# A change to a kernel

A Trainium2 kernel in raw Bass. Each change is traced through the code before it is run; then its result is given, and at the end why.

## The inputs

The reference program's inputs, by name, type and shape:

~~~text
x: float32 [64, 64, 1024]
cond_512: float32 [64, 128]
L0_cond_weights: float32 [4, 64, 64, 3]
L0_cond_biases: float32 [4, 64]
L0_cond_mod_w: float32 [4, 64, 128]
L0_cond_mod_b: float32 [4, 64]
L0_attn_Lambda_ri: float32 [64, 2]
L0_attn_p_ri: float32 [64, 2]
L0_attn_q_ri: float32 [64, 2]
L0_attn_Vc_ri: float32 [64, 64, 2]
L0_attn_Ct_ri: float32 [1, 64, 2]
L0_attn_Bp: float32 [64, 1]
L0_attn_D: float32 [1]
L0_attn_log_step: float32 [1]
L0_cond2_weights: float32 [4, 64, 64, 3]
L0_cond2_biases: float32 [4, 64]
L0_cond2_mod_w: float32 [4, 64, 128]
L0_cond2_mod_b: float32 [4, 64]
L0_ffn_W_base: float32 [1024, 1024]
L0_ffn_b_base: float32 [1024]
L0_ffn_W_router: float32 [8, 1024]
L0_ffn_A: float32 [8, 16, 1024]
L0_ffn_B: float32 [8, 1024, 16]
~~~

## The kernel

This version passes the check below. Parts that the changes do not touch are left out, as marked.

~~~python
import itertools
from contextlib import ExitStack
import numpy as np
import concourse.bass as bass
from concourse import mybir
F32 = mybir.dt.float32
FR = mybir.dt.float32r
I32 = mybir.dt.int32
U32 = mybir.dt.uint32
ALU = mybir.AluOpType
ACT = mybir.ActivationFunctionType
AX = mybir.AxisListType
B, C, L = 64, 64, 1024
# ... lines 14 to 16 left out
TILES = B // 2
LAST = 2 * TILES - 1
# ... lines 19 to 33 left out
DOWN = [b / 8 for b in BLUR]
PAD = 256
BOTH = [sum(UP[i] * DOWN[j - i] for i in range(4) if 0 <= j - i < 4) for j in range(7)]
TAPS = 5
EB = 32
APW = 516
# ... lines 40 to 45 stand in the diff
HALF = (LOW, HIGH)
ALL = slice(0, P)
def constants():
    k = np.arange(L)
    om = np.exp(-2j * np.pi * k / L)
    om[L // 2] = -1.0
# ... lines 52 to 60 left out
    return {
# ... lines 62 to 68 left out
        "c_blur": np.repeat(np.array([[[BOTH[2 * d - p - k] if 0 <= 2 * d - p - k < 7 else 0.0 for d in range(TAPS)]
                                       for k in range(KW)] for p in range(2)], f).reshape(2, KW * TAPS), C, axis=0),
    }
def layouts(v):
    a = {}
    x = v["x"].reshape(TILES, 2, C, H, 2)
    a["x_ph"] = x.transpose(0, 4, 2, 1, 3).reshape(TILES, P, 2, H)
    a["x_row"] = x.transpose(0, 1, 2, 4, 3).reshape(TILES, P, 2, H)
# ... lines 77 to 123 left out
def build(nc, d, out):
    with ExitStack() as ctx:
        def sb(name, shape, dt=F32, c=ctx):
            return c.enter_context(nc.sbuf_tensor(name, shape, dt))
        def sem(name):
            return ctx.enter_context(nc.semaphore(name))
        sh = Shared()
        sh.psum = [ctx.enter_context(nc.psum_tensor(f"psum{i}", [P, 2, 512], F32)) for i in range(4)]
        sh.kpad = nc.dram_tensor("kpad", [1, PAD + L], F32, kind="Internal").ap()
        sh.x1d = nc.dram_tensor("x1d", [TILES, P, 2, H], F32, kind="Internal").ap()
# ... lines 134 to 139 left out
        sh.r_h = sb("r_h", [P, 2, TAPS, C], FR)
        sh.r_l = sb("r_l", [P, 2, TAPS, C], FR)
# ... lines 142 to 146 left out
        sh.tabs = sb("tabs", [P, 2, NTAB, B])
# ... lines 148 to 188 left out
def edge_pairs():
    return ((LOW, 0, slice(2, 7, 2), LOW, slice(0, 3)), (LOW, 1, slice(0, 5, 2), LOW, slice(1, 4)),
# ... lines 191 to 200 left out
        ins = nc.gpsimd.tensor_copy(sh.xe[to, :, s, k], xg[frm, :, s, i])
# ... lines 202 to 211 left out
        ins = nc.scalar.activation(sh.xe[to, :, s, k], xg[frm, :, s, i], ACT.Copy)
# ... lines 213 to 216 left out
        ins = nc.tensor.matmul(bank[:, 0:EB * 10], sh.m0f[:, e // 2, q, :], sh.xe[:, :, :, 2 * q:2 * q + 5],
                               start=q == 0, stop=q == 1)
# ... lines 219 to 222 left out
        ins = nc.tensor.matmul(bank[:, 0:EB * 8], sh.em1[:, e // 2, q, :], sh.ae[:, :, :, q:q + 4], start=q == 0, stop=q == 1)
# ... lines 224 to 227 left out
        ins = nc.tensor.matmul(bank[LOW, 0:EB * 12], sh.em2[:, e // 2, q, :],
                               view(flat4(sh.de), q, (18, EB), (11, 2), (1, 6)), start=q == 0, stop=q == 1)
# ... lines 230 to 233 left out
        ins = nc.tensor.matmul(bank[LOW, 0:EB * 4], sh.em3[:, e // 2, q, :], sh.ee[:, :, :, q:q + 2], start=q == 0, stop=q == 2)
# ... lines 235 to 251 left out
def edge_ve0(nc, ve, sh, e, bank):
    V, c, g = nc.vector, e // 2, EB * (e % 2)
# ... lines 254 to 259 left out
    V.tensor_copy(sh.apadf[HIGH, :, 2], prod[HIGH, :, 1, 4]).then_inc(sh.pad_ready, 1)
    edge_link(ve, sh, V.tensor_tensor(sh.ae[:, :, :, :], prod, edge_tab(sh, e, T_B1, 5), ALU.add))
    V.memset(sh.ae[HIGH, :, 0, 0:1], 0.0)
    V.memset(sh.ae[LOW, :, 1, 4:5], 0.0).then_inc(sh.edge_a, 1)
def edge_pads(nc, eng, sh, e):
# ... lines 265 to 269 left out
    pool.tensor_tensor(sh.apad_l[:, c, g:g + EB, :], sh.apadf[:, :, :], sh.apad_h[:, c, g:g + EB, :].bitcast(F32),
                       ALU.subtract).then_inc(sh.apad_ready, 1)
def edge_pads_first(nc, ve, sh):
    V = nc.vector
# ... lines 274 to 276 left out
    V.tensor_tensor(sh.apad_l[:, 0, 0:EB, :], sh.apadf[:, :, :], sh.apad_h[:, 0, 0:EB, :].bitcast(F32),
                    ALU.subtract).then_inc(sh.apad_ready, 1)
def edge_double_first(nc, act, sh, bank):
    act.wait_ge(sh.edge_first, 1)
    for half, shift in ((LOW, 0), (HIGH, 1)):
# ... lines 282 to 287 left out
    V, g = nc.vector, EB * (e % 2)
# ... lines 289 to 293 left out
    ins = V.tensor_tensor(corner, corner, sh.tabs[:, e // 2, T_C0:T_C0 + 2, g:g + EB].rearrange("p s b -> p b s"), ALU.add)
# ... lines 295 to 298 left out
    for half, shift in ((LOW, 0), (HIGH, 1)):
# ... lines 300 to 304 left out
    V = nc.vector
# ... lines 306 to 308 left out
    for half, odd in ((LOW, 0), (HIGH, 1)):
        ins = V.tensor_tensor(view(flat4(sh.ee), 1, (8, EB), (3, 2), (1, 3), rows=half), prod[:, :, :, odd:6:2],
                              edge_tab(sh, e, T_B3, 3, LOW), ALU.add)
    ins.then_inc(sh.edge_mid, 1)
def edge_ve3(nc, ve, sh, e, bank):
    V, c, g = nc.vector, e // 2, EB * (e % 2)
    ve.wait_ge(sh.pe_edge, 4 * e + 4)
    prod = bank[LOW, 0:EB * 4].rearrange("p (b s n) -> p b s n", s=2, n=2)
    edge_link(ve, sh, V.tensor_tensor(prod, prod, edge_tab(sh, e, T_S4, 2, LOW), ALU.mult))
    for half, odd in ((LOW, 1), (HIGH, 0)):
        ins = V.tensor_scalar(sh.vfix[half, c, g:g + EB, :], prod[:, :, :, odd], sh.vec[LOW, 1, c, 3:4], None, ALU.add)
    ins.then_inc(sh.vfix_ready, 1)
def program(nc, d, out, sb, sem, sh):
    psum, ident, m0f, m0_h, m0_l, cm_h, cm_l, w3T = sh.psum, sh.ident, sh.m0f, sh.m0_h, sh.m0_l, sh.cm_h, sh.cm_l, sh.w3T
    tabs, iota8, vec = sh.tabs, sh.iota8, sh.vec
    r_h, r_l, x1w = sh.r_h, sh.r_l, sh.x1w
# ... lines 325 to 350 left out
    c1_h = sb("c1_h", [P, 3, 2, C], FR)
    c1_l = sb("c1_l", [P, 3, 2, C], FR)
# ... lines 353 to 367 left out
    with ExitStack() as early:
# ... lines 369 to 400 left out
        r_f = tb("r_f", [P, 2, TAPS, C])
        r_t = tb("r_t", [P, 2, TAPS, C])
        blurc = tb("blurc", [P, KW, TAPS])
# ... lines 404 to 426 left out
    r_terms, r_sum, r_hi, r_lo = sem("r_terms"), sem("r_sum"), sem("r_hi"), sem("r_lo")
# ... lines 428 to 449 left out
    in_hi, in_lo = sem("in_hi"), sem("in_lo")
    l0_done, a_hi, a_lo, a_pad = sem("l0_done"), sem("a_hi"), sem("a_lo"), sem("a_pad")
    a_odd, as_sum, as_hi, as_lo = sem("a_odd"), sem("as_sum"), sem("as_hi"), sem("as_lo")
    x1w_in = sem("x1w_in")
    y1_hi, y1_lo, step1_done, c1_hi, c1_lo = sem("y1_hi"), sem("y1_lo"), sem("step1_done"), sem("c1_hi"), sem("c1_lo")
    step2_done, blur = sem("step2_done"), sem("blur")
# ... lines 456 to 461 stand in the diff
    s4_tail, x1_tail = sem("s4_tail"), sem("x1_tail")
    xo_ready, pe_gate, gate_step, act_exp = sem("xo_ready"), sem("pe_gate"), sem("gate_step"), sem("act_exp")
    hw_ready, pe_hwT, hwT_hi, hwT_lo = sem("hw_ready"), sem("pe_hwT"), sem("hwT_hi"), sem("hwT_lo")
    pe_out, out_ready, out_part = sem("pe_out"), sem("out_ready"), sem("out_part")
    bt_in, bt_hi, bt_lo, bbase_in = sem("bt_in"), sem("bt_hi"), sem("bt_lo"), sem("bbase_in")
    ps_step, ps_p = psum[0][:, 0, :], psum[0][:, 1, :]
    ps_q = psum[1]
    ps_taps = ps_step[:, 0:6 * C].rearrange("p (n b c) -> p n b c", n=3, b=2)
# ... lines 470 to 477 left out
    def at(g, n=1, i=0):
        return n * g + i + 1
    def here(*tiles_):
        return all(0 <= g <= LAST for g in tiles_)
    def place(g):
        return g // TILES, g % TILES
    def one(t):
        return slice(t, t + 1)
    def batch(t, b):
        return slice(2 * t + b, 2 * t + b + 1)
# ... lines 488 to 494 left out
    def turn_is(i, *which):
        return i in which
    def by_thirds(k):
        return k >= TILES - 2
    def parts(k, m):
        return TILES - 2 + 3 * (k - TILES + 2) + m + 1
    def style(i, stage):
        return i == STYLE_TURN + stage
    def group(g):
        return g // (TILES // 2) if g % (TILES // 2) == 0 else None
    ps_late = ps_q[:, 1, :]
    ps_style, ps_demod = (ps_step, ps_late), (ps_p, ps_late)
# ... lines 507 to 510 left out
    def fold(buf, sums):
        slots, tasks = iter(range(8)), []
        for to, half, terms in sums:
            spare = [buf[half, P * n:P * n + P].rearrange("p (c o) -> p c o", c=2) for n in itertools.islice(slots, len(terms) - 1)]
            tasks.append((to, [(w, f, at_) for (w, f), at_ in zip(terms, [to] + spare)]))
        return tasks
    def fold1():
        return fold(xr[:, :, :].rearrange("p q n -> p (q n)"),
                    [(sh.em1[hs, :, q, HALF[p]], hs,
                      [(w1[hs, :, k, :], UP[2 * o + 1 - p + k]) for k in range(KW) if 0 <= 2 * o + 1 - p + k < 4])
                     for hs, q, o in ((LOW, 0, 0), (HIGH, 0, -1), (LOW, 1, 1)) for p in range(2)])
    def fold3():
        return fold(xo[:, :],
                    [(sh.em3[HALF[i % 2], :, i // 2, :], HALF[i % 2],
                      [(w3T[HALF[i % 2], :, k, :], DOWN[i - k]) for k in range(KW) if 0 <= i - k < 4]) for i in range(6)])
    def edges(i, stage):
# ... lines 527 to 532 stand in the diff
        return here(g) and place(g)[0] == 1
    def chunk(i):
        return 0 <= i - CHUNK_TURN < CHUNKS
    def blurred(engine, queue, c):
        queue.wait_ge(w3_in, 32)
        for k, to in enumerate((r_f[:, c, :, :], r_t[:, 0, :, :], r_t[:, 1, :, :])):
            engine.tensor_tensor(to, w3T[:, c, k, :].unsqueeze(1).to_broadcast([P, TAPS, C]),
                                 blurc[:, k, :].unsqueeze(2).to_broadcast([P, TAPS, C]), ALU.mult).then_inc(r_terms, 1)
# ... lines 541 to 545 left out
    with nc.Block() as block:
        @block.sync
        def _(sp):
# ... lines 549 to 573 left out
            def body(i):
                if first(i - 2):
                    _, t = place(i - 2)
# ... lines 577 to 580 left out
                if second(i - 2):
                    _, t = place(i - 2)
                    row = P * t
                    if turn_is(i - 2, LAST):
# ... lines 585 to 587 left out
                    else:
                        if turn_is(i - 2, LAST - 1):
# ... lines 590 to 593 left out
                if here(i + 2) and not turn_is(i, -2):
                    s, t = place(i + 2)
# ... lines 596 to 598 left out
                if second(i - 1):
                    _, t = place(i - 1)
                    if t == 0:
                        sp.wait_ge(x1_out, 32 * TILES)
# ... lines 603 to 607 left out
                if turn_is(i, 0):
                    to_dram()
                if here(i + 1):
                    sp.wait_ge(blur, at(i + 1))
                    if not here(i):
                        sp.wait_ge(pads_ready, 1)
                    if here(i):
                        sp.wait_ge(vs_lo, at(i))
                    for b in range(2):
                        for half_, o in ((LOW, 0), (HIGH, C)):
                            sp.dma_start(vm_ff[half_, b, o:o + 7 * C],
                                         vv[HALF[b], :, :].rearrange("p k c -> p (k c)")).then_inc(vm_in[b], 16)
                if first(i - 1):
                    _, t = place(i - 1)
# ... lines 622 to 624 left out
                if turn_is(i, -1):
                    later_loads()
                if turn_is(i, 0):
# ... lines 628 to 633 left out
                if turn_is(i, TILES):
                    sp.wait_ge(s_lo, TILES)
                    sp.dma_start(xo[:, :], d["ffn_B"]).then_inc(bt_in, 16)
                if second(i - 1):
                    _, t = place(i - 1)
# ... lines 639 to 646 left out
            def ends(g):
                sp.wait_ge(x1_out, 32 * (TILES // 2 if g == 0 else TILES))
# ... lines 649 to 654 left out
            sp.wait_ge(out_done, 16 * (TILES - 1) + 16 * len(sums))
        @block.gpsimd
        def _(pool):
            G = nc.gpsimd
            G.memset(zero[:, :], 0.0).then_inc(zero_set, 1)
            G.memset(flat4(sh.xe), 0.0)
            G.memset(flat4(sh.de), 0.0)
            G.memset(flat4(sh.ee), 0.0)
            G.memset(flat4(sh.em1), 0.0).then_inc(sh.edge_pads, 1)
            for t in (xs_h, xs_l):
                G.memset(t[:, :, 0:1].bitcast(F32), 0.0)
            for o in (0, 7 * C):
                G.memset(vm_ff[:, :, o:o + C], 0.0)
            for t in (as_h, as_l):
                ins = G.memset(t[:, :, Q:Q + 1].bitcast(F32), 0.0)
            ins.then_inc(pads_ready, 1)
            pool.wait_ge(pads_ready, 1)
            def squares(c):
                pool.wait_ge(wT1_in if c else wT_in, 16)
                w = wT[:, c, :, :, :].rearrange("p l k o -> p (l k o)")
                G.tensor_tensor(wsq[:, c, :, :, :].rearrange("p l k o -> p (l k o)"), w, w, ALU.mult).then_inc(wsq_step, 1)
            def square_sums(c):
                pool.wait_ge(wsq_step, 2 * c + 1)
                G.tensor_tensor(wsq[:, c, :, 0, :], wsq[:, c, :, 0, :], wsq[:, c, :, 1, :], ALU.add).then_inc(wsq_step, 1)
            def square_sums_end(c):
                pool.wait_ge(wsq_step, 2 * c + 2)
                for h in range(2):
                    ins = G.tensor_tensor(wsqT[:, c, :, h, :], wsq[:, c, :, 0, :], wsq[:, c, :, 2, :], ALU.add)
                ins.then_inc(wsqT_ready, 1)
            def summed(c):
                return w1[LOW, c, :, :], wT[:, c, 2, :, :], wT[:, c, 3, :, :]
            def tap_sums(c):
                pool.wait_ge(fold_in, 32)
                for l, s in enumerate(summed(c)):
                    for h in range(2):
                        ins = G.tensor_tensor(wsum[:, l, c, h, :], s[:, 0, :], s[:, 1, :], ALU.add)
                ins.then_inc(wsum_step, 1)
            def tap_sums_end(c):
                pool.wait_ge(wsum_step, 2 * c + 1)
                for l, s in enumerate(summed(c)):
                    for h in range(2):
                        ins = G.tensor_tensor(wsum[:, l, c, h, :], wsum[:, l, c, h, :], s[:, 2, :], ALU.add)
                ins.then_inc(wsum_step, 1)
            def mats_low(c):
                pool.wait_ge(mats_hi, 2 * c + 1)
                G.tensor_tensor(cm_l[:, c, :, :], cmf[:, c, :, :], cm_h[:, c, :, :].bitcast(F32), ALU.subtract)\
                    .then_inc(mats_lo, 1)
# ... lines 702 to 707 stand in the diff
            blurred(G, pool, 0)
            tap_sums(0)
            tap_sums_end(0)
            mats_low(0)
            r_low(0)
            pool.wait_ge(mats_hi, 2)
            G.tensor_tensor(m0_l[:, :, :, :], m0f[:, :, :, :], m0_h[:, :, :, :].bitcast(F32), ALU.subtract).then_inc(mats_lo, 1)
            def folded(n, tasks):
                pool.wait_ge(em_first, n)
                pool.wait_ge(in_lo, 1)
                for r in range(1, KW):
                    for to, terms in tasks:
                        if r < len(terms):
                            ins = G.tensor_tensor(to, to, terms[r][2], ALU.add)
# ... lines 722 to 725 left out
            def combined(g):
                pool.wait_ge(pair_out, at(g, 2, 1))
                pool.wait_ge(third_out, at(g, 2, 1))
                G.tensor_tensor(v3[:, :, 1:H:2], v3[:, :, 1:H:2], by_odd, ALU.subtract).then_inc(v3_odd, 1)
                pool.wait_ge(v3_odd, at(g, 2, 0))
                G.tensor_tensor(v3[:, :, 1:H - 1:2], v3[:, :, 1:H - 1:2], v3[:, :, 2:H:2], ALU.subtract).then_inc(v3_odd, 1)
                pool.wait_ge(v3_odd, at(g, 2, 1))
                G.tensor_tensor(v3[:, :, 0:H:2], v3[:, :, 0:H:2], by_odd, ALU.add).then_inc(v3_val, 1)
            def sum_low(g):
                pool.wait_ge(s_hi, at(g))
                G.tensor_tensor(s_l[:, :, :].rearrange("m j (b c) -> m j b c", b=2), s_sum,
                                s_h[:, :, :].rearrange("m j (b c) -> m j b c", b=2).bitcast(F32), ALU.subtract).then_inc(s_lo, 1)
            def pair_sums(g):
                pool.wait_ge(vm_lo, at(g, 2, 1))
                G.tensor_tensor(vs_f, vm_f[:, :, :, 0, :], vm_f[:, :, :, 1, :], ALU.add).then_inc(vs_sum, 1)
            def pair_sums_low(g):
# ... lines 742 to 744 left out
                G.tensor_tensor(vs_l[:, :, :, :], vs_f, vs_h[:, :, :, :].bitcast(F32), ALU.subtract)\
                    .then_inc(vs_lo, 1)
            def inputs(g):
                pool.wait_ge(in_hi, at(g))
                G.tensor_tensor(xs_l[:, :, 1:H + 1], xin[:, :, :], xs_h[:, :, 1:H + 1].bitcast(F32), ALU.subtract).then_inc(in_lo, 1)
            def column_sums_low(g):
                pool.wait_ge(as_hi, at(g))
                G.tensor_tensor(as_l[:, :, 0:Q], a_f[:, :, :], as_h[:, :, 0:Q].bitcast(F32), ALU.subtract)\
                    .then_inc(as_lo, 1)
            def body(i):
                if here(i):
# ... lines 756 to 758 left out
                if here(i):
                    combined(i)
                if second(i - 1):
                    _, t = place(i - 1)
                    pool.wait_ge(bbase_in, 16 * (t + 1))
                    pool.wait_ge(x1r_in, 32 * (t + 1))
                    G.tensor_tensor(xo[:, :].rearrange("p (n q) -> p n q", q=2), xr[:, :, :].rearrange("p q n -> p n q"),
                                    xo[:, :].rearrange("p (n q) -> p n q", q=2), ALU.add).then_inc(xo_ready, 1)
                if any(edges(i, n) for n in (2, 3)) or 2 <= i <= 6:
                    pool.wait_ge(v3_val, at(i))
                    if second(i - 1):
                        pool.wait_ge(xo_ready, place(i - 1)[1] + 1)
                for half in range(2):
                    for e in edges(i, 2 + half):
                        edge_lay(nc, pool, sh, e, half)
                for e in edges(i, 4):
                    edge_pads(nc, pool, sh, e)
                if turn_is(i, 2):
                    squares(1)
                if turn_is(i, 3):
                    square_sums(1)
                    mats_low(1)
                if turn_is(i, 4):
                    square_sums_end(1)
                if turn_is(i, 5):
                    tap_sums(1)
                if turn_is(i, 6):
# ... lines 786 to 791 stand in the diff
                    inputs(1)
                    column_sums_low(0)
                    pair_sums(0)
                else:
                    if here(i + 1):
                        pair_sums(i + 1)
                        column_sums_low(i + 1)
                    if here(i + 2):
# ... lines 800 to 802 left out
        def _(act):
            A = nc.scalar.activation
# ... lines 805 to 815 left out
            def roots_of(c):
                act.wait_ge(var_ready, c + 1)
                A(dema[:, c, :, :], demt[:, c, :, :], ACT.Sqrt).then_inc(root_ready, 1)
            def mats_high(c):
                act.wait_ge(cm1_in if c else cm_in, 16)
                A(cm_h[:, c, :, :], cmf[:, c, :, :], ACT.Copy).then_inc(mats_hi, 1)
            def terms_of(tasks):
                for to, terms in tasks:
                    for w, f, place_ in terms:
                        ins = A(place_, w, ACT.Copy, scale=f)
                ins.then_inc(em_first, 1)
            def rate_times_roots():
                act.wait_ge(rate_ready, 1)
                act.wait_ge(roots_in, 16)
                A(den, roots[:, 0:2, :], ACT.Copy, scale=stp[:, 4:5]).then_inc(rate_out, 1)
            def toeplitz():
                act.wait_ge(pe_toep, 1)
                act.wait_ge(kcol_pad, 1)
                A(kcol[:, 1:L + 1].rearrange("p (a b) -> p a b", a=2), ps_toep, ACT.Copy).then_inc(kcol_ready, 1)
                act.wait_ge(kcol_ready, 1)
                for r in range(2):
                    ins = A(sh.tail_h[:, r, :, :], tail(r), ACT.Copy)
                ins.then_inc(tail_hi, 1)
                A(toep_h[:, 0, :], kcol[:, 1:L + 1:2], ACT.Copy).then_inc(toep_hi, 1)
            def toeplitz_differences():
                act.wait_ge(tdif_ready, 1)
                A(toep_h[:, 1:3, :], tdif[:, :, :], ACT.Copy).then_inc(toep_hi, 1)
            def r_high(c):
                act.wait_ge(r_sum, 2 * c + 2)
                A(r_h[:, c, :, :], r_f[:, c, :, :], ACT.Copy).then_inc(r_hi, 1)
            loads()
            act.wait_ge(zero_set, 1)
            A(warm[:, :], zero[0:1, 0:1], ACT.Sqrt)
            mats_high(0)
            roots_of(0)
            rate_times_roots()
# ... lines 852 to 855 left out
            def pairs_high():
                act.wait_ge(m0_in, 16)
                A(m0_h[:, :, :, :], m0f[:, :, :, :], ACT.Copy).then_inc(mats_hi, 1)
            def tab(c, t, b, i):
                return tabs[:, c, i, batch(t, b)]
            def scaled1(g):
                c, t = place(g)
# ... lines 863 to 865 left out
                for b in range(2):
                    ins = A(y1_h[:, :, b, :], x1w[:, c, :, :], ACT.Copy, scale=tab(c, t, b, T_S2))
                ins.then_inc(y1_hi, 1)
            def composed1(g):
                c, t = place(g)
                act.wait_ge(step1_done, at(g))
                for b in range(2):
                    ins = A(c1_h[:, :, b, :], ps_taps[:, :, b, :], ACT.Copy, scale=tab(c, t, b, T_S3))
                ins.then_inc(c1_hi, 1)
            def composed2(g):
                for b in range(2):
# ... lines 877 to 879 left out
                    A(vm_h[:, b, :], vm_ff[:, b, :], ACT.Copy).then_inc(vm_hi, 1)
            def column_sums(g):
                act.wait_ge(as_sum, at(g))
                A(as_h[:, :, 0:Q], a_f[:, :, :], ACT.Copy).then_inc(as_hi, 1)
            def pair_sums(g):
                act.wait_ge(vs_sum, at(g))
                A(vs_h[:, :, :, :], vs_f, ACT.Copy).then_inc(vs_hi, 1)
            def inputs(g):
                c, t = place(g)
                act.wait_ge(xin_in, 16 * (g + 1))
                for b in range(2):
                    ins = A(xin[:, b, :], xin[:, b, :], ACT.Copy, scale=tab(c, t, b, T_IN))
                ins.then_inc(in_scaled, 1)
            def inputs_high(g):
                act.wait_ge(in_scaled, at(g))
                A(xs_h[:, :, 1:H + 1], xin[:, :, :], ACT.Copy).then_inc(in_hi, 1)
            def layer0(g):
                c, t = place(g)
                for b in range(2):
# ... lines 899 to 901 left out
                    if b == 0 and group(g) is not None:
                        act.wait_ge(sh.apad_ready, group(g) + 1)
                    A(a_f[:, b, 0:1], sh.apad_h[:, c, batch(t, b), 1].bitcast(F32), ACT.Identity,
                      bias=sh.apad_l[:, c, batch(t, b), 1].bitcast(F32))
                    A(a_f[:, b, 1:Q], ps_x[:, b, 2:H:2], ACT.Copy, scale=tab(c, t, b, T_S1)).then_inc(a_odd, 1)
                    A(by_parity(a_h, b), ps_x[:, b, :].rearrange("p (m r) -> p r m", r=2), ACT.Copy, scale=tab(c, t, b, T_S1))\
                        .then_inc(a_hi, 1)
            def pads(g):
                c, t = place(g)
                act.wait_ge(a_hi, at(g, 2, 1))
                act.wait_ge(a_lo, at(g, 2, 1))
                for to, pad in ((a_h, sh.apad_h), (a_l, sh.apad_l)):
                    whole = to[:, :, :].rearrange("p b n -> p (b n)")
                    ins = A(view(whole, 0, (APW, 2), (Q + 1, 2), (1, 2)),
                            pad[:, c, batches(t), :].rearrange("p b (s n) -> p b s n", s=2).bitcast(F32), ACT.Copy)
                ins.then_inc(a_pad, 1)
            def row_ends(g):
                c, t = place(g)
                act.wait_ge(v3_val, at(g))
                if group(g) is not None:
                    act.wait_ge(sh.vfix_ready, group(g) + 1)
                A(v3[:, :, 0:H:H - 1], sh.vfix[:, c, batches(t), :], ACT.Copy).then_inc(v3_fix, 1)
            def pair_evacuated(g, b):
                c, t = place(g)
# ... lines 926 to 928 left out
                A(view(vbuf, H * b, (2 * H + b - H * b, 2), (2, Q)), ps_pair.rearrange("p (r m) -> p r m", r=2), ACT.Identity,
                  scale=tab(c, t, b, T_S4), bias=tab(c, t, b, T_BETA)).then_inc(pair_out, 1)
            def third_evacuated(g):
                c, t = place(g)
                act.wait_ge(third_done, at(g, 2, 1))
                for b in range(2):
                    A(v3[:, b, 1:H:2], ps_third[:, Q * b:Q * b + Q], ACT.Identity, scale=tab(c, t, b, T_S4),
                      bias=tab(c, t, b, T_BETA4)).then_inc(third_out, 1)
            def turned(g):
                act.wait_ge(tr_done, at(g))
                if by_blocks(g):
                    act.wait_ge(pe_out, place(g)[1])
                A(u_h[:, :, :, :].rearrange("m k b c -> m b k c"), ps_x[:, :, :].rearrange("m b (k c) -> m b k c", c=C), ACT.Copy)\
                    .then_inc(u_hi, 1)
            def first_turns():
# ... lines 944 to 950 left out
                A(tmp, den, ACT.Square).then_inc(sq_ready, 1)
# ... lines 952 to 974 left out
            def body(i):
                if here(i):
                    pair_sums(i)
                if by_blocks(i - 1):
                    act.wait_ge(tr_done, at(i - 1))
                    if here(i):
                        pair_evacuated(i, 0)
                    turned(i - 1)
                else:
                    if here(i - 1):
                        turned(i - 1)
                    if turn_is(i, 1):
                        toeplitz()
                    if here(i):
                        pair_evacuated(i, 0)
                if chunk(i - 1):
# ... lines 991 to 993 left out
                    A(wt_h[:, o], wst[:, :], ACT.Copy).then_inc(w_hi, 1)
                if first(i - 1):
                    act.wait_ge(sum_ready, at(i - 1))
                    A(s_h[:, :, :].rearrange("m j (b c) -> m j b c", b=2), s_sum, ACT.Copy).then_inc(s_hi, 1)
                if turn_is(i, 1):
                    toeplitz_differences()
                if here(i):
                    pair_evacuated(i, 1)
                    third_evacuated(i)
                if turn_is(i, TILES + 1):
                    act.wait_ge(s4_done, TILES)
                    act.wait_ge(bt_in, 16)
                    A(bt_h, xo[:, :], ACT.Copy, scale=LORA).then_inc(bt_hi, 1)
                if here(i + 1):
# ... lines 1008 to 1010 left out
                if here(i + 1):
# ... lines 1012 to 1014 left out
                if here(i) and not by_blocks(i):
                    row_ends(i)
                if second(i - 1):
                    _, t = place(i - 1)
                    act.wait_ge(gate_step, GATE * t + 4)
                    A(gate[:, 1:2], gate[:, 0:1], ACT.Exp).then_inc(act_exp, 1)
                if here(i + 2):
                    inputs(i + 2)
                    inputs_high(i + 2)
                if here(i + 2):
                    composed1(i + 2)
                if turn_is(i, 2):
                    mats_high(1)
                if turn_is(i, 6):
                    r_high(1)
                if style(i, -1):
                    roots_of(1)
            first_turns()
            for i in range(1, 66):
                body(i)
        @block.vector
        def _(ve):
            V = nc.vector
            steps = [0]
            def link(ins):
# ... lines 1040 to 1062 left out
            def scales(c):
                S = [sty[:, c, l, :] for l in range(NL)]
                D = [dem[:, c, l, :] for l in range(NL)]
                T = [tabs[:, c, i, :] for i in range(NTAB)]
                V.tensor_copy(T[T_IN], S[0])
                V.tensor_tensor(T[T_S2], S[1], S[2], ALU.mult)
                V.tensor_tensor(T[T_S3], D[2], S[3], ALU.mult).then_inc(mid_ready, 1)
# ... lines 1070 to 1072 left out
            def shifts(c):
                T = [tabs[:, c, i, :] for i in range(NTAB)]
                V.tensor_tensor(T[T_B2], sty[:, c, 2, :], vec[:, 1, c, 1:2].to_broadcast([P, B]), ALU.mult)
                V.memset(tabs[:, c, T_C0:T_C0 + 2, :], 0.0)
                link(V.tensor_tensor(T[T_B3], sty[:, c, 3, :], vec[:, 1, c, 2:3].to_broadcast([P, B]), ALU.mult))
                V.tensor_scalar(tabs[LOW, c, T_C0, :], T[T_B2][LOW], -UP[0], None, ALU.mult)
                link(V.tensor_scalar(tabs[HIGH, c, T_C0 + 1, :], T[T_B2][HIGH], -UP[3], None, ALU.mult))
                link(V.tensor_scalar(T[T_B2], T[T_B2], sum(UP), None, ALU.mult))
            def through(c, l):
                ve.wait_ge(pe_beta, 3 * c + l + 1)
                x_, ps = xmid[:, c, :], ps_beta[c][:, B * l:B * l + B]
                scale, shift = ((T_S2, T_B2), (T_S3, T_B3), (T_S4, None))[l]
                link(V.tensor_tensor(x_, ps, tabs[:, c, scale, :], ALU.mult))
                beta_read[c, l] = steps[0]
                if l < 2:
                    V.tensor_tensor(x_, x_, tabs[:, c, shift, :], ALU.add).then_inc(beta_ready, 1)
                else:
                    link(V.tensor_tensor(x_, x_, vec[:, 1, c, 3:4].to_broadcast([P, B]), ALU.add))
                    V.tensor_scalar(tabs[:, c, T_BETA, :], x_, 0.5, None, ALU.mult)
                    V.tensor_scalar(tabs[:, c, T_BETA4, :], x_, 2.0, None, ALU.mult).then_inc(beta_tab, 1)
# ... lines 1093 to 1098 left out
            def state_vectors():
# ... lines 1100 to 1106 left out
                for xr_, xim, re, im, nim in XS:
                    V.scalar_tensor_tensor(out=re, in0=yv[:, :, 1], scalar=xim, in1=re, op0=ALU.mult, op1=ALU.add)
                    last = V.scalar_tensor_tensor(out=nim, in0=yv[:, :, 0], scalar=xim, in1=im, op0=ALU.mult,
                                                  op1=ALU.subtract)
# ... lines 1111 to 1159 left out
            def times(re, im, ar, ai, br, bi):
# ... lines 1161 to 1164 left out
                V.tensor_tensor(re, cx[:, 12, :], cx[:, 13, :], ALU.subtract)
                link(V.tensor_tensor(im, cx[:, 14, :], cx[:, 15, :], ALU.add))
            def transfer():
# ... lines 1168 to 1184 left out
                for c in range(2):
                    last = V.tensor_tensor(Y[10 + c], F[0][c], Y[8 + c], ALU.subtract)
# ... lines 1187 to 1204 left out
            def toeplitz():
                ve.wait_ge(kcol_ready, 1)
                V.tensor_tensor(tdif[:, 0, :], kcol[:, 0:L:2], kcol[:, 1:L + 1:2], ALU.subtract)
                V.tensor_tensor(tdif[:, 1, :], kcol[:, 2:L + 2:2], kcol[:, 1:L + 1:2], ALU.subtract).then_inc(tdif_ready, 1)
                ve.wait_ge(tail_hi, 1)
                for r in range(2):
                    ins = V.tensor_tensor(sh.tail_l[:, r, :, :], tail(r), sh.tail_h[:, r, :, :].bitcast(F32), ALU.subtract)
                ins.then_inc(toep_lo, 1)
                ve.wait_ge(toep_hi, 1)
                V.tensor_tensor(toep_l[:, 0, :], kcol[:, 1:L + 1:2], toep_h[:, 0, :].bitcast(F32), ALU.subtract).then_inc(toep_lo, 1)
            def toeplitz_differences():
                ve.wait_ge(tdif_ready, 1)
                ve.wait_ge(toep_hi, 2)
                V.tensor_tensor(toep_l[:, 1:3, :], tdif[:, :, :], toep_h[:, 1:3, :].bitcast(F32), ALU.subtract).then_inc(toep_lo, 1)
            def scaled1(g):
                c, t = place(g)
                if g > 2:
                    if t == 0:
                        ve.wait_ge(mid_ready, c + 1)
                    for b in range(2):
                        ins = V.tensor_scalar(y1_h[:, :, b, :], x1w[:, c, :, :], tabs[:, c, T_S2, batch(t, b)], None, ALU.mult)
                    ins.then_inc(y1_hi, 1)
                ve.wait_ge(y1_hi, at(g))
                for b in range(2):
# ... lines 1229 to 1235 stand in the diff
                    ins = V.scalar_tensor_tensor(out=c1_l[:, :, b, :], in0=ps_taps[:, :, b, :],
                                                 scalar=tabs[:, c, T_S3, batch(t, b)], in1=c1_h[:, :, b, :].bitcast(F32),
                                                 op0=ALU.mult, op1=ALU.subtract)
                ins.then_inc(c1_lo, 1)
            def composed_out(g):
                ve.wait_ge(step2_done, at(g))
# ... lines 1242 to 1244 left out
                V.tensor_copy(vv[:, :, :], ps_step[:, 0:7 * C].rearrange("p (k c) -> p k c", c=C)).then_inc(blur, 1)
            def composed2(g):
                for b in range(2):
                    ve.wait_ge(vm_hi, at(g, 2, b))
                    V.tensor_tensor(vm_l[:, b, :], vm_ff[:, b, :], vm_h[:, b, :].bitcast(F32), ALU.subtract).then_inc(vm_lo, 1)
            def layer0(g):
                c, t = place(g)
                for b in range(2):
                    ve.wait_ge(a_hi, at(g, 2, b))
                    V.scalar_tensor_tensor(out=by_parity(a_l, b), in0=ps_x[:, b, :].rearrange("p (m r) -> p r m", r=2),
                                           scalar=tabs[:, c, T_S1, batch(t, b)], in1=by_parity(a_h, b).bitcast(F32),
                                           op0=ALU.mult, op1=ALU.subtract).then_inc(a_lo, 1)
                ve.wait_ge(a_odd, at(g, 2, 1))
                for b in range(2):
                    ins = V.scalar_tensor_tensor(out=a_f[:, b, :], in0=ps_x[:, b, 1:H:2],
                                                 scalar=tabs[:, c, T_S1, batch(t, b)], in1=a_f[:, b, :],
                                                 op0=ALU.mult, op1=ALU.add)
                ins.then_inc(as_sum, 1)
            def turned(g):
                ve.wait_ge(u_hi, at(g))
                V.tensor_tensor(u_l[:, :, :, :].rearrange("m k b c -> m b k c"),
                                ps_x[:, :, :].rearrange("m b (k c) -> m b k c", c=C),
                                u_h[:, :, :, :].rearrange("m k b c -> m b k c").bitcast(F32), ALU.subtract).then_inc(u_lo, 1)
# ... lines 1268 to 1308 left out
            def router_end(k):
                g = GATE * k
                V.tensor_tensor(gate[:, 0:1], top[:, 1:2], top[:, 0:1], ALU.subtract).then_inc(gate_step, 1)
# ... lines 1312 to 1330 left out
            def lora(k):
# ... lines 1332 to 1334 left out
                V.tensor_tensor(hwT_l, ps_hwT, hwT_h.bitcast(F32), ALU.subtract).then_inc(hwT_lo, 1)
# ... lines 1336 to 1396 left out
            def crowded(i):
                return bool(edges(i, 1)) or turn_is(i, 5) or any(style(i, k) for k in (-3, 0, 1, 2))
            def inserted(i):
# ... lines 1400 to 1403 left out
                if turn_is(i, 5):
# ... lines 1405 to 1419 left out
            def body(i):
                if here(i - 1):
# ... lines 1422 to 1424 left out
                if turn_is(i, 1):
                    toeplitz()
                if here(i + 1):
                    composed_out(i + 1)
                if here(i + 2):
                    scaled1(i + 2)
                if turn_is(i, 1):
                    toeplitz_differences()
                if chunk(i - 1):
# ... lines 1434 to 1436 left out
                    V.tensor_tensor(wt_l[:, o], wst[:, :], wt_h[:, o].bitcast(F32), ALU.subtract).then_inc(w_lo, 1)
                if turn_is(i, TILES + 1):
                    ve.wait_ge(bt_hi, 1)
                    V.scalar_tensor_tensor(out=bt_l, in0=xo[:, :], scalar=LORA, in1=bt_h.bitcast(F32),
                                           op0=ALU.mult, op1=ALU.subtract).then_inc(bt_lo, 1)
                row_ends(i)
                if second(i - 1):
                    inserted(i)
                if here(i + 1):
                    layer0(i + 1)
                if not second(i - 1):
                    inserted(i)
                if by_blocks(i):
                    turn(i, 0, 4)
                if second(i - 1):
                    router_begin(place(i - 1)[1])
                if by_blocks(i):
                    turn(i, 4, 10)
                if second(i - 1):
                    router_end(place(i - 1)[1])
                if here(i + 1):
                    composed2(i + 1)
                if first(i - 1):
                    residual_begin(i - 1)
                    if crowded(i) and here(i + 2):
                        composed1(i + 2)
                    residual_end(i - 1)
                if here(i + 2) and not (first(i - 1) and crowded(i)):
                    composed1(i + 2)
                if second(i - 1):
                    lora(place(i - 1)[1])
                if by_blocks(i):
                    turn(i, 10, 16)
                if second(i - 1):
                    output(place(i - 1)[1])
# ... lines 1472 to 1475 left out
        def _(pe):
            def product(to, parts, first_, last):
                ins = None
                for n, (stat_h, stat_l, mov_h, mov_l) in enumerate(parts):
                    end = last and n == len(parts) - 1
                    nc.tensor.matmul(to, stat_h, mov_h, start=first_ and n == 0, stop=False, skip_group_check=True)
                    nc.tensor.matmul(to, stat_h, mov_l, start=False, stop=False, skip_group_check=True)
                    ins = nc.tensor.matmul(to, stat_l, mov_h, start=False, stop=end, skip_group_check=True)
# ... lines 1484 to 1489 left out
            def demod(c):
                pe.wait_ge(wsqT_ready, c + 1)
                pe.wait_ge(ssq_ready, c + 1)
                for l in range(NL):
                    ins = nc.tensor.matmul(ps_demod[c][:, B * l:B * l + B], wsqT[:, c, l, :, :].rearrange("p a b -> p (a b)"),
                                           ssq[LOW, c, l, :], start=True, stop=True)
                ins.then_inc(pe_demod, 1)
            def constant(c, l):
                pe.wait_ge(wsum_step, 2 * c + 2)
                pe.wait_ge(beta_ready, 3 * c + l + 1)
                nc.tensor.matmul(ps_beta[c][:, B * l:B * l + B], wsum[:, l, c, :, :].rearrange("p a b -> p (a b)"),
                                 xmid[LOW, c, :] if l else tabs[LOW, c, T_B1, :], start=True, stop=True).then_inc(pe_beta, 1)
# ... lines 1502 to 1526 left out
            def layer0(g):
                c, _ = place(g)
# ... lines 1529 to 1534 left out
            def step1(g):
                c, _ = place(g)
                if g in (0, TILES):
                    pe.wait_ge(mats_lo, 1 if g == 0 else 3)
                pe.wait_ge(y1_lo, at(g))
                for lag in range(2):
                    ins = product(ps_step[:, P * lag:P * (lag + 2)],
                                  [(cm_h[:, c, lag, :], cm_l[:, c, lag, :], y1_h[:, :, :, :].rearrange("p n b o -> p (n b o)"),
                                    y1_l[:, :, :, :].rearrange("p n b o -> p (n b o)"))], lag == 0, lag == 1)
                ins.then_inc(step1_done, 1)
            def step2(g):
                c, _ = place(g)
# ... lines 1547 to 1557 stand in the diff
                    pe.wait_ge(a_pad, at(g))
                else:
                    pe.wait_ge(pair_out, at(g, 2, 0))
                pe.wait_ge(vm_hi, at(g, 2, b))
                pe.wait_ge(vm_lo, at(g, 2, b))
                for r, o in ((0, EVEN), (1, 1)):
                    ins = product(ps_pair[:, Q * r:Q * r + Q],
# ... lines 1565 to 1581 left out
            def s4(g, i):
# ... lines 1583 to 1591 left out
                for to, done, tb, stat in ((ps_p, s4_both, 0, None), (ps_q[:, 0, :], None, 1, 0), (ps_q[:, 1, :], s4_done, 2, 1)):
                    if stat == 1:
                        edges_read(i)
                    for j in range(3):
                        st = (s_h[:, j, :], s_l[:, j, :]) if stat is None else rows(2 * j + stat)
                        n = H - P * j
                        ins = product(to[:, P * j:H], [(*st, toep_h[:, tb, 0:n], toep_l[:, tb, 0:n])], j == 0, j == 2)
                    if done is not None:
# ... lines 1600 to 1604 left out
            def ffn_by_parts(g):
                ps, o, w = thirds[0]
                pe.wait_ge(u_hi, at(g))
                for j in range(KT):
                    for wt in (wt_h, wt_l):
                        nc.tensor.matmul(ps, rows(j)[0], wt[:, WCOLS * j + o:WCOLS * j + o + w], start=j == 0 and wt is wt_h,
                                         stop=False, skip_group_check=True)
                pe.wait_ge(u_lo, at(g))
                for j in range(KT):
                    ins = nc.tensor.matmul(ps, rows(j)[1], wt_h[:, WCOLS * j + o:WCOLS * j + o + w], start=False, stop=False,
                                           skip_group_check=True)
# ... lines 1616 to 1662 left out
            def body(i):
                if here(i):
# ... lines 1665 to 1667 left out
                if here(i + 1):
                    step2(i + 1)
                if here(i):
# ... lines 1671 to 1673 left out
                for k, stage in enumerate((edge_pe0, edge_pe1, edge_pe2, edge_pe3)):
                    for e in edges(i, 4 + k):
                        if i - 2 < TILES:
                            pe.wait_ge(x1_ready, i - 1)
                        else:
                            pe.wait_ge(out_ready, i - 1 - TILES)
# ... lines 1680 to 1689 left out
                if here(i + 1):
                    if here(i - 1):
# ... lines 1692 to 1701 left out
                if second(i - 1):
# ... lines 1703 to 1707 left out
                    if t == 0:
                        pe.wait_ge(x1_ready, TILES)
# ... lines 1710 to 1712 left out
                    (ffn_by_parts(i - 1) if turn_is(i - 1, LAST) else ffn(0)).then_inc(pe_gate, 1)
# ... lines 1714 to 1780 left out
~~~

## The check

Each version is built for the chip and then run in the instruction-level simulator with its race detector on. The run must end, and the outputs must be finite and agree with the reference within bounds. A version can fail by a data race, a semaphore race, a deadlock, NaN or inf, wrong values, a read of memory that it has not written, or a refusal by the build. The simulator fills memory that was never written with NaN and refuses most reads of bytes that still belong to an earlier tile.

## Change 1, to the kernel above

~~~diff
--- before.py
+++ after.py
@@ -40,6 +40,7 @@
 T_IN, T_S1, T_B1, T_S3, T_B2, T_S2, T_B3, T_S4, T_BETA, T_BETA4, T_C0, T_C1, NTAB = range(13)
 GATE = 10
 EDGE_TURN = {1: 5, 2: 24, 3: 35}
+STACKED = TILES + 3
 STYLE_TURN = 16
 CHUNK_TURN = 3
 LOW, HIGH = slice(0, C), slice(C, P)
@@ -456,6 +457,7 @@
     pair_done, pair_out, third_done, third_out = sem("pair_done"), sem("pair_out"), sem("third_done"), sem("third_out")
     v3_odd, v3_val, v3_fix, tr_done = sem("v3_odd"), sem("v3_val"), sem("v3_fix"), sem("tr_done")
     in_scaled = sem("in_scaled")
+    rx_ready = sem("rx_ready")
     u_hi, u_lo = sem("u_hi"), sem("u_lo")
     odd_out, sum_ready, s_hi, s_lo = sem("odd_out"), sem("sum_ready"), sem("s_hi"), sem("s_lo")
     s4_both, s4_done, x1_both, x1_ready = sem("s4_both"), sem("s4_done"), sem("x1_both"), sem("x1_ready")
@@ -527,6 +529,8 @@
         return [e for e, t in EDGE_TURN.items() if i == t + stage]
     def by_blocks(g):
         return here(g) and TILES < g < LAST
+    def stacked(g):
+        return here(g) and g >= STACKED
     def first(g):
         return here(g) and place(g)[0] == 0
     def second(g):
@@ -702,6 +706,12 @@
             def r_low(c):
                 pool.wait_ge(r_hi, c + 1)
                 G.tensor_tensor(r_l[:, c, :, :], r_f[:, c, :, :], r_h[:, c, :, :].bitcast(F32), ALU.subtract).then_inc(r_lo, 1)
+            def last_tap_tables():
+                pool.wait_ge(step2_done, TILES)
+                for half in HALF:
+                    G.tensor_copy(r_h[half, 0, :, :], r_h[LOW, 1, :, :].bitcast(F32))
+                G.memset(r_l[HIGH, 0, :, :].bitcast(F32), 0.0)
+                G.tensor_copy(r_l[LOW, 0, :, :], r_l[LOW, 1, :, :].bitcast(F32)).then_inc(rx_ready, 1)
             squares(0)
             square_sums(0)
             square_sums_end(0)
@@ -786,6 +796,8 @@
                     tap_sums_end(1)
                 if turn_is(i, 9):
                     r_low(1)
+                if turn_is(i, TILES):
+                    last_tap_tables()
                 if turn_is(i, -1):
                     folded(1, fold1())
                     folded(2, fold3())
@@ -1229,7 +1241,20 @@
                     ins = V.scalar_tensor_tensor(out=y1_l[:, :, b, :], in0=x1w[:, c, :, :], scalar=tabs[:, c, T_S2, batch(t, b)],
                                                  in1=y1_h[:, :, b, :].bitcast(F32), op0=ALU.mult, op1=ALU.subtract)
                 ins.then_inc(y1_lo, 1)
+            def composed1_stacked(g):
+                c, t = place(g)
+                ve.wait_ge(c1_hi, at(g))
+                for b in range(2):
+                    scalar = tabs[:, c, T_S3, batch(t, b)]
+                    V.scalar_tensor_tensor(out=c1_h[HIGH, 2, b, :], in0=ps_taps[LOW, 2, b, :], scalar=scalar[LOW],
+                                           in1=c1_h[LOW, 2, b, :].bitcast(F32), op0=ALU.mult, op1=ALU.subtract)
+                    ins = V.scalar_tensor_tensor(out=c1_l[:, 0:2, b, :], in0=ps_taps[:, 0:2, b, :], scalar=scalar,
+                                                 in1=c1_h[:, 0:2, b, :].bitcast(F32), op0=ALU.mult, op1=ALU.subtract)
+                ins.then_inc(c1_lo, 1)
             def composed1(g):
+                if stacked(g):
+                    composed1_stacked(g)
+                    return
                 c, t = place(g)
                 ve.wait_ge(c1_hi, at(g))
                 for b in range(2):
@@ -1547,11 +1572,18 @@
                 if g in (0, TILES):
                     pe.wait_ge(r_lo, c + 1)
                 pe.wait_ge(c1_lo, at(g))
-                for n in range(3):
+                if g == STACKED:
+                    pe.wait_ge(rx_ready, 1)
+                for n in range(2 if stacked(g) else 3):
                     ins = product(ps_step[:, C * n:C * (n + TAPS)],
                                   [(c1_h[:, n, :, :].rearrange("p b o -> p (b o)"), c1_l[:, n, :, :].rearrange("p b o -> p (b o)"),
                                     r_h[:, c, :, :].rearrange("p d o -> p (d o)"), r_l[:, c, :, :].rearrange("p d o -> p (d o)"))],
                                   n == 0, n == 2)
+                if stacked(g):
+                    taps = c1_h[:, 2, :, :].rearrange("p b o -> p (b o)")
+                    for t in (r_h, r_l):
+                        ins = nc.tensor.matmul(ps_step[:, 2 * C:2 * C + TAPS * C], taps, t[:, 0, :, :].rearrange("p d o -> p (d o)"),
+                                               start=False, stop=t is r_l, skip_group_check=True)
                 ins.then_inc(step2_done, 1)
             def pair(g, b):
                 if b == 0:
~~~

### Trace

1. Hunks in order.
- `STACKED = TILES + 3` = 35.
- New semaphore `rx_ready`.
- `stacked(g)`: true for g = 35..63.
- Pool `last_tap_tables()`: waits `step2_done >= 32`, writes `r_h[LOW/HIGH, 0]`, memsets `r_l[HIGH, 0]`, writes `r_l[LOW, 0]`, increments `rx_ready`.
- Pool `body`: calls it at turn i = 32.
- Vector `composed1_stacked(g)`: writes `c1_h[HIGH, 2]` and `c1_l[:, 0:2]`, reads `ps_taps` and `c1_h`; `composed1` diverts to it.
- PE `step2`: waits `rx_ready` at g = 35; for stacked g, two `product` trips plus two matmuls on slot c = 0 of `r_h`, `r_l`.

2. Does Pool overwrite slot 0 while PE reads it? `place(g)` gives c = 0 for g = 0..31. `step2_done` rises once per g, on the last matmul, so 32 means step2(31) finished. The Trainium skill, "TensorE: Matmul & The Clock Gate", states that matmuls complete in program order. Closed by `pool.wait_ge(step2_done, TILES)`. Pool's own `r_low(0)` read of `r_h[:, 0]` precedes `r_lo`, awaited by step2(0), hence also behind that wait.

3. Sources of the copies. `r_h[LOW, 1]` is written by ACT `r_high(1)`; Pool waited `r_hi >= 2` in `r_low(1)` at turn 9. `r_l[LOW, 1]` is written by Pool itself in `r_low(1)`, which increments `r_lo` to 2. Pool never waits on `r_lo`. Is there a chain? `step2_done >= 32` covers step2(31), which precedes step2(32), the one that waits `r_lo >= 2`, so that wait does not help. Next candidate: `sum_low`, `combined` and others wait on semaphores Pool itself raises: `pool.wait_ge(v3_odd, at(g, 2, 0))` and `pool.wait_ge(v3_val, at(i))` wait on later Pool instructions. The Trainium skill, "GPSIMD Engine Reference", says core k serves partitions 16k..16k+15 of every instruction, works through its shares in sequence, and an instruction completes only when all eight cores are done. `r_low(1)` at turn 9 is followed by `combined(10)`..`combined(32)`, each waiting on completed full-partition Pool instructions issued after it. The copy also reads LOW into LOW, the same cores. Closed by `pool.wait_ge(v3_odd, ...)` in `combined(i)` before the call at turn 32.

4. Neighbours inside `last_tap_tables`. Four instructions, destinations `r_h[LOW,0]`, `r_h[HIGH,0]`, `r_l[HIGH,0]`, `r_l[LOW,0]`, all disjoint; sources are slot 1 only. No read of a neighbour's output. Only the fourth increments `rx_ready`, and it covers LOW partitions only. Does it cover the HIGH writes? Completion needs all eight cores, idle ones included, each having passed the earlier instructions, so the increment follows them. The LOW-to-HIGH copy starts at partition 0 and writes at 64, single input, SBUF only, so no PSUM on Pool. The memset goes through `.bitcast(F32)`; the copies write FR from an F32 view.

5. Deadlock on the new waits? Pool at turn 32 needs step2(31), issued by PE in turn 30 (`step2(i + 1)`). Pool has already run `combined(32)`, which needs `pair_out` of g = 32, downstream of step2(32). The wait is met on arrival. PE waits `rx_ready >= 1` in step2(35), turn 34; Pool raises it in turn 32, needing only PE work of turns up to 32 or 33. One increment, one wait value: no ambiguity. Later stacked tiles follow in PE order.

6. The vector write `c1_h[HIGH, 2, b, :]`. ACT `composed1(g)` writes all of `c1_h[:, :, b, :]` and raises `c1_hi` on its last instruction; vector waits `c1_hi >= at(g)` first, so write-after-write is ordered. The next ACT write, `composed1(g+1)`, waits `step1_done >= at(g+1)`. PE issues step2(g) in turn g-1, and ACT's `composed1(i + 2)` places step1(g+1) in the same turn; the call of `step1` is in lines left out. Step2(g) waits `c1_lo >= at(g)`, and the vector read of `ps_taps` must finish before step1(g+1) rewrites `ps_step`; step2(g) itself overwrites that bank after `c1_lo`, and `step2(i + 1)` stands near the top of the PE body. The new write sits before the same `c1_lo` increment as the reads of `c1_h`, so it shares their ordering.

7. Vector neighbours. For each b: first instruction reads `c1_h[LOW, 2, b]`, writes `c1_h[HIGH, 2, b]`; second reads `c1_h[:, 0:2, b]`, writes `c1_l[:, 0:2, b]`. Index n = 2 against n = 0:2, partitions HIGH against LOW, b = 0 against b = 1: no instruction reads another's output. `c1_lo` rides on the last one.

8. Operand legality. First instruction: `in0` PSUM, `in1` SBUF at partition 0, `scalar[LOW]` SBUF at partition 0; output at 64. The Trainium skill, "VectorE: DVE Perf Modes", says the back end compares start partitions of the SBUF inputs, pointer scalar included; both are 0. Only one tensor input is in PSUM, only one in SBUF. Shapes: [64, 64] throughout. Matmul: `taps` is [128, 128], moving [128, 5·64 = 320], output columns 128..448, inside the 512 of `ps_step`.

9. Accumulation. g = 35: n = 0 starts, columns 0..320; n = 1 columns 64..384, new columns 320..384 overwritten since bits are clear; the first added matmul covers 128..448, overwriting 384..448 and adding elsewhere; the second adds. `stop` falls on the `r_l` matmul, which carries `step2_done`. One increment per g remains.

10. Arithmetic. Old n = 2 term: over 128 partitions, h·rh + h·rl + l·rh. New: stationary LOW = h_LOW, HIGH = l_LOW. With `r_h[:,0]` = (rh_LOW, rh_LOW): h·rh + l·rh; with `r_l[:,0]` = (rl_LOW, 0): h·rl. The LOW part matches exactly. The HIGH part is dropped; is it zero? `c_blur` puts p = 0 on LOW, p = 1 on HIGH, with index 2d - p - k in 0..6, nonzero on HIGH, so `r` does not vanish there. The question falls on `ps_taps[HIGH, 2]`, columns 256..384. Step1 writes `ps_step[:, P*lag : P*(lag+2)]`: lag 0 covers 0..256, lag 1 covers 128..384. So n = 2 is `cm[:, c, 1]` applied to the second y1 block only. Read as parity pairs, y1 holds taps in two pair-slots (3 taps, up to index 2) and `cm` holds a 3-tap convolution; the composed filter has 5 taps, indices 2n + parity, so n = 2 holds tap 4 on LOW and a nonexistent tap 5 on HIGH. The function name `last_tap_tables` agrees. The layout of `cm` and `x1w` is in lines left out; the printed shapes are consistent with a zero HIGH half but do not prove it.

11. Stale `c1_l[:, 2]` is not read for stacked g. Slot 0 has other printed readers only for c = 0, all finished; any reader of `sh.r_h` in the omitted lines is unseen. No new SBUF or PSUM.

12. No printed line yields a race, deadlock or refusal. The riskiest new access is PE's read of `r_h[:, 0]`/`r_l[:, 0]` after Pool rewrites them, closed by `pe.wait_ge(rx_ready, 1)`, with the rewrite closed by `pool.wait_ge(step2_done, TILES)`. Residual risks: a nonzero HIGH half of tap n = 2 (wrong values), and the single increment covering four Pool writes. The version is expected to pass.

Verdict before the run: it passes the check (chance of passing: 77 in 100).

### Result

The version failed with a data race.

~~~text
RaceCondition: Serialization hazard (Pool instruction with Q7 core 4 writing SBUF partitions 64-79 then Pool instruction with Q7 core 0 writing SBUF partitions 64-79): the earlier instruction is Pool instruction #354 and engine Pool is only synchronized with Pool instructions through #353 when the current instruction issues; two Q7 cores both reading, or both writing, the same 16 SBUF partitions at the same time can corrupt data and hang the Pool engine (seen on trn2 hardware). Make the Pool engine wait for the earlier instruction's completion before it issues the current one.
Earlier instruction:
I-1780 :  PL TensorTensor wait:S[v3_odd]>=66 out=[dt.float32@vbuf_set:[[1536, 128], [2, 512]]] in=[dt.float32@vbuf_set:[[1536, 128], [2, 512]], dt.float32@vbuf_set+1024:[[1536, 128], [1, 2], [2, 256]]] op=AluOpType.add  update:S[v3_val]++1
Current instruction:
I-1783 :  PL TensorCopy out=[dt.float32r@r_h_set+40960:[[640, 64], [1, 320]]] in=[dt.float32@r_h_set+320:[[640, 64], [1, 320]]] 
~~~

## Trying a fix

The message pairs Pool #354, the `v3_val` add that ends `combined(32)`, with the `r_h[HIGH, 0]` copy (I-1783). The add starts at partition 0, so core 4 writes 64-79. The copy reads from 0 but writes from 64, so core 0 writes 64-79. The last wait on Pool's own work, `v3_odd` 66, covers only #353. The `half` loop of `last_tap_tables` set this off. A repair can supply the add's completion, `v3_val` 33, before the copies. The same slip stands on the way out: the HIGH copy and the HIGH memset put core 0 on 64-79, and `pair_sums(33)` follows on full partitions with no Pool completion awaited in between. Waiting on `rx_ready` at the function's end closes that. Inside the function, partitions 64-79 stay with core 0.

~~~diff
--- before.py
+++ after.py
@@ -709,8 +709,10 @@
             def last_tap_tables():
                 pool.wait_ge(step2_done, TILES)
+                pool.wait_ge(v3_val, at(TILES))
                 for half in HALF:
                     G.tensor_copy(r_h[half, 0, :, :], r_h[LOW, 1, :, :].bitcast(F32))
                 G.memset(r_l[HIGH, 0, :, :].bitcast(F32), 0.0)
                 G.tensor_copy(r_l[LOW, 0, :, :], r_l[LOW, 1, :, :].bitcast(F32)).then_inc(rx_ready, 1)
+                pool.wait_ge(rx_ready, 1)
             squares(0)
             square_sums(0)
~~~

`combined(32)` raises `v3_val` to 33 before the call, and the fourth instruction raises `rx_ready`, so neither wait can deadlock. Together they separate both changes of core assignment, and the next `v3_val` increment comes after the wait in Pool order. The chief remaining risk is that wrong values appear once the race is gone, if the HIGH half of tap 2 is not zero; unseen readers of slot 0 are a smaller one. Chance of passing: 87 in 100.

The patched version passed the check.

The run confirms that the two waits together clear the race without deadlock, and that the outputs agree with the reference; the patched version was not run on a chip. The fault is cured, at the price of overlap between Pool instructions: the LOW copy waits too. The `rx_ready` wait was not tested alone, and the full-partition reach of `pair_sums(33)` rests on left-out definitions. Whether `edge_lay` needs such an exit wait is left out as well.

## Why change 1 failed

The rule comes from the message: two Q7 cores must not both read, or both write, the same 16 partitions at once, even in different tensors. Before the change no printed Pool instruction at turn 32 crossed halves, so `pool.wait_ge(v3_val, at(i))` could be skipped: `second(31)` is false, `edges(32, n)` is empty and `2 <= i <= 6` fails. The message reports corruption and hangs on trn2.

The trace in hindsight. Step 4 went wrong. It noted "The LOW-to-HIGH copy starts at partition 0 and writes at 64" but closed on "all disjoint; sources are slot 1 only". It assumed that disjoint bytes make Pool neighbours safe, looked only inside `last_tap_tables`, and examined neither the Pool instruction before it nor the one after.

Step 3 took "core k serves partitions 16k..16k+15" as general. Cores are counted from the operand's start partition, so the map holds only for start 0. Its `v3_odd` wait covers the first two instructions of `combined(32)`, not the third. Step 3 also wrongly counted `sum_low` among the waits on semaphores that Pool raises, since ACT raises `s_hi`. The `v3_odd` chain alone still covers `r_low(1)`. Step 12's "No printed line yields a race, deadlock or refusal" was therefore false.

The printed `pool.wait_ge(v3_val, at(i))` ahead of `edge_lay`, whose condition is false at i = 32, was the clue.

Steps 2 and 5 hold. Both risks named in step 12 stand in the patched version and did no harm there: the dropped HIGH half agreed with the reference within bounds, and the single `rx_ready` increment over four Pool writes passed the race detector.

To carry over. When a change adds a Pool instruction, count the cores from the start partition of each operand. Compare its reads with the reads, and its writes with the writes, of the Pool instructions before and after it that no completion wait separates from it. Where two different cores meet on the same 16 partitions, Pool must wait for completion of the earlier instruction before it issues the later one, even where the tensors differ. A `memset` that starts at partition 64 counts too, although it has no input. Evaluate conditional waits at the exact turn of the new call.
